# A change to a kernel

A Trainium2 kernel in raw Bass. Each change is traced through the code before it is run; then its result is given, and at the end why.

## The inputs

From the reference program:

~~~python
kernel_name = 'mk_adaln_ffn_d1_seqx_r4_e3c43f'
~~~

The reference program's inputs, by name, type and shape:

~~~text
x: float32 [16, 256, 512]
cond_2048: float32 [16, 512]
L0_cond_W_emb: float32 [512, 1024]
L0_cond_b_emb: float32 [1024]
L0_cond_g_norm: float32 [512]
L0_cond_W_qkv: float32 [512, 1536]
L0_cond_g_q: float32 [32]
L0_cond_g_k: float32 [32]
L0_cond_W_out: float32 [512, 512]
L0_ffn_w_fc: float32 [2048, 512]
L0_ffn_w_proj: float32 [512, 2048]
~~~

## The kernel

This version passes the check below. Parts that the changes do not touch are left out, as marked.

~~~python
from contextlib import ExitStack
import concourse.bass as bass
from concourse import mybir
F32 = mybir.dt.float32
F16 = mybir.dt.float16
BF16 = mybir.dt.bfloat16
ACT = mybir.ActivationFunctionType
ALU = mybir.AluOpType
AX = mybir.AxisListType.X
P = 128
B, N, D = 16, 256, 512
HEADS = 16
DH = D // HEADS
F = 4 * D
TT = N // P
KT = D // P
FT = F // P
HPG = P // DH
GROUPS = HEADS // HPG
QKV_W = 3 * D
EPS = 1e-6
LOGIT_SCALE = DH ** -0.5
UNITS = FT // 2
VW = DH + 1
MROW = 3 * DH
STACK_ROWS = MROW + 1
ROW_COPIES = 4
LO_Q, HI_Q, HI_K, LO_K = range(4)
# ... lines 29 to 32 left out
WQ_SCALE = 64.0
# ... lines 34 to 38 left out
BEHIND = 2
QKV = [[("qkv", n, k) for k in range(KT)] for n in range(4)]
V = [[("v", t, k) for k in range(KT)] for t in range(TT)]
PROJ0, PROJ1 = [[("proj", t, e) for e in range(UNITS)] for t in range(TT)]
FILLER = [QKV[1][0:2], QKV[1][2:4], PROJ1[0:2], PROJ1[2:4],
          PROJ1[4:5], QKV[2][0:2], QKV[2][2:4], PROJ1[5:6],
          QKV[3][0:2], QKV[3][2:4], PROJ1[6:7], PROJ1[7:8],
          V[0][0:3], PROJ0[0:2], V[0][3:4], []]
# ... lines 47 to 53 stand in the diff
FOLD_AT, RMS_AT, RS2_AT, STAT_AT, OUT1_AT = 11, 3, 12, 14, 14
HSQ_AT = {1: (0,), 2: (1,), 3: (2,), 4: (3,), 5: (4,), 6: (5,), 8: (6,), 9: (7,)}
# ... lines 56 to 69 stand in the diff
def nth(b, per, k):
    return b * per + k
def tile_no(t):
    return TT - t
def live(b):
    return b is not None and not (isinstance(b, int) and b < 0)
def stages(i):
    if not isinstance(i, int):
        return i - 2, i - 1, i, i + 1, i + 2
    return tuple(b if 0 <= b < B else None for b in range(i - 2, i + 3))
def first(b):
    return isinstance(b, int) and b == 0
# ... lines 82 to 88 left out
    _, ffn, att, qkv, pre = stages(i)
# ... lines 90 to 99 left out
def adaln_ffn_kernel(nc, x, xT, condT, w_emb, b_emb, g_norm, g_qk, w_qkv, w_out, w_fcT, w_projT, out):
    with ExitStack() as ctx:
        def sb(name, shape, dt=F32):
            return ctx.enter_context(nc.sbuf_tensor(name, shape, dt))
        def bank(name):
            return ctx.enter_context(nc.psum_tensor(name, [P, 512], F32))
        def sem(name):
            return ctx.enter_context(nc.semaphore(name))
        wq_hi = sb("wq_hi", [P, KT, QKV_W], F16)
        wq_lo = sb("wq_lo", [P, KT, QKV_W], F16)
# ... lines 110 to 113 left out
        ident = sb("ident", [P, P])
# ... lines 115 to 117 left out
        cond_sb = sb("cond_sb", [P, KT, B])
        bemb_sb = sb("bemb_sb", [P, 2 * KT])
# ... lines 120 to 122 left out
        mod_a = sb("mod_a", [P, KT, B])
        mod_s = sb("mod_s", [P, KT, B])
        cur_a = sb("cur_a", [P, KT])
# ... lines 126 to 133 stand in the diff
        colsum = sb("colsum", [P, D])
        xT_sb = sb("xT_sb", [P, KT, N])
        xtok = sb("xtok", [P, TT, D])
        xres = sb("xres", [P, TT, D])
        junk = sb("junk", [P, D], BF16)
# ... lines 139 to 164 left out
        xn1 = sb("xn1", [P, TT, D])
        yT_hi = sb("yT_hi", [P, KT, N], F16)
        yT_lo = sb("yT_lo", [P, KT, N], F16)
        hg = sb("hg", [P, UNITS, 512])
        hq = sb("hq", [P, UNITS, 512])
# ... lines 170 to 178 left out
        res = sb("res", [P, D])
        u = xT_sb
        emb_raw = stk[:, :, :, :].rearrange("p h a n -> p (h a n)").bitcast(F32)
# ... lines 182 to 196 stand in the diff
        YT = [T, FB[1]]
        SB = [bank("SA"), bank("SB")]
# ... lines 199 to 206 stand in the diff
        ld_xtok = sem("ld_xtok")
        ld_xres = sem("ld_xres")
        dma_m = sem("dma_m")
        dma_stk = [sem(f"dma_stk{j}") for j in range(HPG)]
        st_out = sem("st_out")
# ... lines 212 to 217 stand in the diff
        s_ones = sem("s_ones")
        wq_h = sem("wq_h")
        wq_l = sem("wq_l")
        wo_i = sem("wo_i")
        wo_h = sem("wo_h")
        s_abs = sem("s_abs")
# ... lines 224 to 231 stand in the diff
        fc_done = sem("fc_done")
        proj_done = sem("proj_done")
# ... lines 234 to 284 left out
        def run(engine, iteration, qkv_weights, first_weights, last_weights):
            iteration(-2)
            qkv_weights()
            iteration(-1)
            first_weights()
            iteration(0)
            last_weights()
            iteration(1)
            iteration(2)
            with engine.Fori(3, B - 2) as i:
                iteration(i)
            iteration(B - 2)
            iteration(B - 1)
            iteration(B)
            iteration(B + 1)
        def piece_bank(b, n):
# ... lines 301 to 324 stand in the diff
                                 ).then_inc(ld_ffn[k], 16)
            def iteration(i):
                late, ffn, att, qkv, pre = stages(i)
                if pre is not None:
# ... lines 329 to 346 stand in the diff
                if late is not None:
                    sp.wait_ge(out_r, nth(late, TT, TT))
                    sp.dma_start(out_t[late], xres[:, :, :]).then_inc(st_out, 16)
# ... lines 350 to 357 stand in the diff
                    if att is not None:
                        sp.wait_ge(s_done, nth(att, HEADS, HEADS))
                    else:
                        sp.wait_ge(emb_done, 1)
                    for j in range(HPG):
                        src, dst = slice(DH * j, DH * j + DH), slice(GROUPS * j, GROUPS * j + GROUPS)
                        for w in range(2):
                            sp.dma_start(stk[0:DH, dst, w, :], qkT[src, :, HI_Q + w, :]).then_inc(dma_stk[j], 16)
                        for c, first in ((1, LO_Q), (2, HI_Q)):
# ... lines 367 to 375 stand in the diff
            with sp.Fori(3, B - 2) as i:
                iteration(i)
            for i in range(B - 2, B + 2):
                iteration(i)
            sp.wait_ge(st_out, nth(B - 1, 16, 16))
        @block.gpsimd
        def _(pool):
            pool.memset(ident[:, :], 0.0).then_inc(c_id, 1)
            pool.wait_ge(c_id, 1)
            pool.affine_select(out=ident[:, :], in_=ident[:, :], compare_op=ALU.not_equal, fill=1.0, base=0,
                               pattern=[[-1, P]], channel_multiplier=1).then_inc(c_pool, 1)
# ... lines 387 to 416 stand in the diff
                    for t in range(TT):
# ... lines 418 to 441 left out
                for h in range(HEADS):
# ... lines 443 to 448 left out
                    if qkv is not None and h in square_at(qkv):
                        n = square_at(qkv)[h]
# ... lines 451 to 478 stand in the diff
                pe.wait_ge(s_tern, 8)
                pe.wait_ge(gelu_r, UNITS)
                for k in range(FT):
                    mm = pe.matmul(FB[0][:, :], ones16[:, :], proj_t[:, k, :], start=(k == 0), stop=(k == FT - 1))
                mm.then_inc(s_cs, 1)
            def split_mm(dst, x_hi, x_lo, w_hi, w_lo, first, last):
                pe.matmul(dst, x_hi, w_hi, start=first, stop=False)
                pe.matmul(dst, x_hi, w_lo, start=False, stop=False)
                return pe.matmul(dst, x_lo, w_hi, start=False, stop=last)
            def qkv_mm(dst, t, n, k):
                return split_mm(dst, xn_hi[:, k, t * P:(t + 1) * P], xn_lo[:, k, t * P:(t + 1) * P],
                                wq_hi[:, k, n * D:(n + 1) * D], wq_lo[:, k, n * D:(n + 1) * D],
                                k == 0, k == KT - 1)
            def iteration(i):
                late, ffn, att, qkv, pre = stages(i)
                def open_turn(use):
                    before = turn(i, use)
# ... lines 496 to 501 stand in the diff
                    if k == KT - 1:
                        mm.then_inc(vproj_done, 1)
                def second(b, t, e):
# ... lines 505 to 507 left out
                    for k in range(2 * e, 2 * e + 2):
# ... lines 509 to 511 left out
                        mm = pe.matmul(FB[t][:, :], hs[:, 1, k // 2, col:col + P], proj_t[:, k, :],
                                       start=False, stop=(k == FT - 1))
                    if e == UNITS - 1:
                        mm.then_inc(proj_done, 1)
                def y_turn(t):
# ... lines 517 to 523 left out
                    for k in range(KT):
                        mm = pe.transpose(YT[t][:, k * P:(k + 1) * P], xn1[:, t, k * P:(k + 1) * P], ident[:, :])
# ... lines 526 to 564 left out
                def values(h):
                    g, j = h // HPG, h % HPG
                    pe.wait_ge(plo_r, nth(att, HEADS, h + 1))
                    if h == 0:
                        pe.wait_ge(vlo_r, nth(att, TT, TT))
                    if j == 0 and (g > 0 or live(att - 1)):
                        pe.wait_ge(o_r, nth(att, GROUPS, g) if g else nth(att - 1, GROUPS, GROUPS))
                    for t in range(TT):
                        dst = PV[:, (t * HPG + j) * VW:(t * HPG + j + 1) * VW]
                        for k in range(TT):
                            ph = p_hi[:, h % (BEHIND + 1), k, t * P:(t + 1) * P]
                            pe.matmul(dst, ph, v_hi[:, k, h, :], start=(k == 0), stop=False)
                            pe.matmul(dst[:, 0:DH], ph, v_lo[:, k, h, :], start=False, stop=False)
                            mm = pe.matmul(dst, p_lo[:, h % (BEHIND + 1), k, t * P:(t + 1) * P], v_hi[:, k, h, :],
                                           start=False, stop=(k == TT - 1))
                    mm.then_inc(pv_done, 1)
                def heads_turn(g):
                    pe.wait_ge(o_r, nth(att, GROUPS, g + 1))
                    open_turn(("heads", g))
                    for t in range(TT):
                        mm = pe.transpose(T[:, t * P:(t + 1) * P], o_sb[:, g % 2, t, :], ident[:, :])
                    mm.then_inc(turned, 1)
                def between(item):
                    kind, n, c = item
                    if kind == "qkv" and qkv is not None:
# ... lines 590 to 600 stand in the diff
                                pe.wait_ge(max_r, nth(att, HEADS, HEADS))
                        mm = qkv_mm(piece_bank(qkv, n)[:, :], t, w, c)
                        if c == KT - 1:
                            mm.then_inc(qk_done, 1)
                    if kind == "proj" and ffn is not None:
                        if isinstance(ffn, int) and ffn == 0:
                            if n == 1:
                                pe.wait_ge(s_tern, 8)
                            else:
                                pe.wait_ge(s_cs, 2)
                        second(ffn, n, c)
                    if kind == "v" and qkv is not None:
                        value_proj(n, c)
# ... lines 614 to 647 left out
                for n in range(UNITS):
                    if ffn is not None:
# ... lines 650 to 655 left out
                        for m in range(2):
                            dst = FB[(n + 1) % 2][:, m * N:(m + 1) * N]
                            for k in range(KT):
                                w = fc_t[:, k, (2 * n + m) * P:(2 * n + m + 1) * P]
                                pe.matmul(dst, w, yT_hi[:, k, :], start=(k == 0), stop=False)
                                mm = pe.matmul(dst, w, yT_lo[:, k, :], start=False, stop=(k == KT - 1))
                        mm.then_inc(fc_done, 1)
                    if att is not None and n == 1:
                        group_max(3)
                    if n == MAX_TURN_UNIT and att is not None:
                        pe.wait_ge(max_r, nth(att, HEADS, HEADS))
                        open_turn(("max", 0))
                        for t in range(TT):
                            mm = pe.transpose(T[0:HEADS, t * P:(t + 1) * P], rowmax[:, t, :], ident[:, :])
                        mm.then_inc(turned, 1)
                for item in QKV[0]:
                    between(item)
                for h in range(HEADS):
                    if att is not None:
                        scores(h)
                    if isinstance(i, int) and i == 0 and h == PROJ_SUM_AT:
# ... lines 677 to 682 stand in the diff
                        values(h - BEHIND)
                    kind, n = TURN_AT.get(h, (None, 0))
                    if kind == "piece" and qkv is not None:
                        pe.wait_ge(qkn_r, nth(qkv, 4, n + 1))
                        open_turn(("piece", n))
                        for k in range(KT):
                            mm = pe.transpose(T[:, k * P:(k + 1) * P], qkn[:, n % 2, k * P:(k + 1) * P], ident[:, :])
                        mm.then_inc(turned, 1)
                    if kind == "rms" and pre is not None:
                        pe.wait_ge(rx_r, nth(pre, 1, 1))
                        open_turn(("rms", 0))
                        for t in range(TT):
                            mm = pe.matmul(T[:, t * P:(t + 1) * P], rx[:, t:t + 1].to_broadcast([P, P]),
                                           ident[:, :], start=True, stop=True)
                        mm.then_inc(turned, 1)
                    if kind == "heads" and att is not None:
                        heads_turn(n)
                    if kind == "stats" and ffn is not None:
                        pe.wait_ge(fold_r, nth(ffn, 1, 1))
                        open_turn(("stats", 0))
                        for s in range(2):
                            for t in range(TT):
                                mm = pe.matmul(T[:, s * TT + t:s * TT + t + 1], accf[:, s, t * P:(t + 1) * P],
                                               ones[:, 0:1], start=True, stop=True)
# ... lines 707 to 731 stand in the diff
                    act.wait_ge(cur_s_r, nth(qkv, 1, 1))
# ... lines 733 to 735 left out
                    for k in range(KT):
                        act.activation(xn_hi[:, k, :], u[:, k, :], ACT.Identity, bias=cur_s[:, k:k + 1]
                                       ).then_inc(xhi_r, 1)
                if ffn is not None:
                    for t in range(TT):
                        act.wait_ge(nb1_r, nth(ffn, TT, t + 1))
                        act.activation(xn1[:, t, :], SB[t][:, :], ACT.Identity, bias=nb1[:, t:t + 1],
                                       scale=rs1[:, t:t + 1]).then_inc(xn1_r, 1)
# ... lines 744 to 750 left out
                if pre is not None:
# ... lines 752 to 754 left out
                    for t in range(TT):
                        if t or live(pre - 1):
                            act.wait_ge(ssx_r, nth(pre, TT, t) if t else nth(pre - 1, TT, TT))
                        act.activation(junk[:, :], xtok[:, t, :], ACT.Square, accum_out=ssx[:, t:t + 1]
# ... lines 759 to 767 stand in the diff
                            act.wait_ge(hlo_r, nth(ffn - 1, UNITS, UNITS))
                            act.wait_ge(sumh_r, nth(ffn - 1, UNITS - 1, UNITS - 1))
                        act.activation(hg[:, n, :], FB[(n + 1) % 2][:, :], ACT.Gelu, scale=g_fc16[:, 0:1]
# ... lines 771 to 774 left out
                        act.activation(hs[:, 0, n, :], hg[:, n, :], ACT.Identity, scale=g_inv[:, 0:1]
# ... lines 776 to 778 left out
                for h in range(HEADS):
                    if isinstance(i, int) and i == -1 and WO_AT.get(h) == "hi":
# ... lines 781 to 790 stand in the diff
                        act.activation(src, src, ACT.Exp, scale=LOGIT_SCALE).then_inc(p32_r, 1)
# ... lines 792 to 797 left out
                                       ).then_inc(phi_r, 1)
# ... lines 799 to 804 stand in the diff
                        if n >= 2 or live(qkv - 1):
                            act.wait_ge(ssq_r, nth(qkv, 4, n - 1) if n >= 2 else nth(qkv - 1, 4, 3 + n))
# ... lines 807 to 812 stand in the diff
                        act.wait_ge(turned, turn(i, ("piece", n)) + 1)
# ... lines 814 to 816 left out
                        act.activation(qkT[:, :, (HI_Q, HI_K)[w], t * P:(t + 1) * P], T[:, :].rearrange("p (k n) -> p k n", k=KT),
                                       ACT.Identity, scale=g_k[:, 0:1] if w else 1.0).then_inc(qkhi_r, 1)
# ... lines 819 to 826 left out
            def square_hidden(b, n):
                if live(b - 1) and n == 0:
                    act.wait_ge(sumq_r, nth(b - 1, UNITS - 1, UNITS - 1))
                act.activation(hq[:, n, :], hg[:, n, :], ACT.Square).then_inc(hsq_r, 1)
            def value_hi(b, t):
# ... lines 832 to 834 left out
                act.activation(v_hi[:, t, :, 0:DH], QB[t][:, :].rearrange("p (h d) -> p h d", h=HEADS),
                               ACT.Copy, scale=V_SCALE / QKV_SCALE).then_inc(vhi_r, 1)
# ... lines 837 to 842 left out
            run(act, iteration, qkv_weights, nothing, lambda: act.wait_ge(s_gam, 7))
        @block.vector
        def _(dve):
            dve.wait_ge(ld_const, 64)
# ... lines 847 to 878 stand in the diff
                dve.wait_ge(s_gam, 2 * w + 1)
# ... lines 880 to 889 stand in the diff
                    dve.wait_ge(ld_wo, 16)
                    for k in range(KT):
                        blk = wo_raw[:, k * D + k * P:k * D + (k + 1) * P]
                        dve.tensor_tensor(blk, blk, ident[:, :], ALU.add).then_inc(wo_i, 1)
                if step == "lo":
                    dve.wait_ge(wo_h, 1)
                    dve.scalar_tensor_tensor(wo_lo[:, :, :].rearrange("p k n -> p (k n)"), wo_raw, WO_SCALE,
                                             wo_hi[:, :, :].rearrange("p k n -> p (k n)"), ALU.mult, ALU.subtract
                                             ).then_inc(wo_h, 1)
            def proj_magnitude():
                magnitude(1)
                dve.tensor_scalar(g_fc16[:, :], gam[:, 0:1], 1.0 / XN_SCALE, None, ALU.mult).then_inc(s_gam, 1)
                dve.reciprocal(g_inv[:, :], gam[:, 0:1]).then_inc(s_gam, 1)
# ... lines 903 to 911 stand in the diff
                    dve.wait_ge(cur_s_r, nth(b, 1, 1))
                dve.wait_ge(xhi_r, nth(b, KT, k + 1))
                dve.scalar_tensor_tensor(xn_lo[:, k, :], u[:, k, :], cur_s[:, k:k + 1], xn_hi[:, k, :],
                                         ALU.add, ALU.subtract).then_inc(xlo_r, 1)
            def value_lo(b, t):
                dve.wait_ge(vhi_r, nth(b, TT, t + 1))
                dve.scalar_tensor_tensor(v_lo[:, t, :, :], QB[t][:, :].rearrange("p (h d) -> p h d", h=HEADS),
                                         V_SCALE / QKV_SCALE, v_hi[:, t, :, 0:DH], ALU.mult, ALU.subtract).then_inc(vlo_r, 1)
# ... lines 920 to 927 left out
            def norm_stats(b, t):
                dve.wait_ge(y_done, nth(b, TT, t + 1))
                dve.bn_stats(bn[:, t, :], SB[t][:, :]).then_inc(bn_r, 1)
                dve.wait_ge(c_pool, C_POOL)
# ... lines 932 to 972 left out
            def iteration(i):
# ... lines 974 to 1008 left out
                        input_lo(qkv, k)
# ... lines 1010 to 1017 stand in the diff
                        if live(att - 1):
                            dve.wait_ge(dma_m, nth(att - 1, 16, 16))
                        dve.tensor_scalar(mrow[0:HEADS, :], T[0:HEADS, 0:N], -1.0, None, ALU.mult
                                          ).then_inc(unturned, 1)
                    if ffn is not None:
                        dve.wait_ge(hhi_r, nth(ffn, UNITS, n + 1))
                        dve.scalar_tensor_tensor(hs[:, 1, n, :], hg[:, n, :], g_inv[:, 0:1], hs[:, 0, n, :],
                                                 ALU.mult, ALU.subtract).then_inc(hlo_r, 1)
                    if n == MSX_UNIT and pre is not None:
                        dve.wait_ge(ssx_r, nth(pre, TT, TT))
                        dve.tensor_scalar(msx[:, :], ssx[:, :], 1.0 / D, EPS, ALU.mult, ALU.add).then_inc(msx_r, 1)
                if late is not None:
                    residual(late, 0)
                for h in range(HEADS):
                    if att is not None:
# ... lines 1033 to 1036 left out
                        dve.tensor_tensor(p_lo[:, h % (BEHIND + 1), :, :],
                                          SB[h % 2][:, :].rearrange("p (k n) -> p k n", k=TT),
# ... lines 1039 to 1044 stand in the diff
                        ternary(1, PROJ_AT[h])
                    if isinstance(i, int) and i == 1 and h == COLSUM_AT:
                        dve.wait_ge(s_cs, 1)
                        dve.tensor_copy(colsum[:, :], FB[0][:, :]).then_inc(s_cs, 1)
# ... lines 1049 to 1051 left out
                    if qkv is not None and h in square_at(qkv):
# ... lines 1053 to 1056 left out
                        dve.tensor_reduce(ssq[:, n % 2, :], sq[:, n % 2, :, :], AX, ALU.add).then_inc(ssq_r, 1)
# ... lines 1058 to 1084 left out
                    if kind == "stats" and ffn is not None:
# ... lines 1086 to 1088 left out
                        dve.tensor_scalar(st[:, :, :].rearrange("p s t -> p (s t)"), T[:, 0:2 * TT], 1.0 / F, None,
                                          ALU.mult).then_inc(unturned, 1)
                        dve.wait_ge(unturned, turn(i, ("stats", 0)) + 1)
                        dve.tensor_tensor(st2[:, :], st[:, 0, :], st[:, 0, :], ALU.mult).then_inc(st2_r, 1)
# ... lines 1093 to 1100 left out
                    if h == STAT_AT and ffn is not None:
                        dve.wait_ge(rs2_r, nth(ffn, 1, 1))
                        dve.tensor_scalar(c1[:, :], st[:, 0, :], g_inv[:, 0:1], None, ALU.mult).then_inc(c_r, 1)
                        dve.tensor_scalar(c2[:, :], rs2[:, :], g_both[:, 0:1], None, ALU.mult).then_inc(c_r, 1)
# ... lines 1105 to 1110 left out
                    value_lo(qkv, 0)
                if att is not None:
# ... lines 1113 to 1119 stand in the diff
    import concourse.bacc as bacc
    from concourse.bass_utils import run_bass_kernel_spmd
# ... lines 1122 to 1145 left out
~~~

## The check

Each version is built for the chip and then run in the instruction-level simulator with its race detector on. The run must end, and the outputs must be finite and agree with the reference within bounds. A version can fail by a data race, a semaphore race, a deadlock, NaN or inf, wrong values, a read of memory that it has not written, or a refusal by the build. The simulator fills memory that was never written with NaN and refuses most reads of bytes that still belong to an earlier tile.

## Change 1, to the kernel above

~~~diff
--- before.py
+++ after.py
@@ -47,7 +47,7 @@
 END = V[1][0:1] + [HEADS - 2] + V[1][1:2] + [HEADS - 1] + V[1][2:4]
 SQUARE_AT = {0: 0, 2: 1, 7: 2, 10: 3}
 NORM_AT = {3: 0, 5: 1, 9: 2, 12: 3}
-FIRST_FILLER = {0: QKV[1], 1: QKV[2], 2: QKV[3], 5: V[0][0:2], 6: V[0][2:4]}
+FIRST_FILLER = {0: QKV[1], 1: QKV[2], 2: QKV[3], 5: V[0][0:2], 6: V[0][2:4], 9: V[1][0:2], 10: V[1][2:4]}
 FIRST_SQUARE_AT, FIRST_NORM_AT = {0: 0, 1: 1, 4: 2, 6: 3}, {3: 0, 5: 1, 7: 2, 9: 3}
 TURN_AT = {4: ("piece", 0), 6: ("heads", 0), 7: ("piece", 1), 8: ("rms", 0), 10: ("heads", 1),
            11: ("piece", 2), 12: ("stats", 0), 13: ("piece", 3), 14: ("heads", 2)}
@@ -56,14 +56,14 @@
 SUMS_BEFORE = {0: [("h", n) for n in range(1, 6)], 7: [("h", 6), ("h", 7)] + [("q", n) for n in range(1, 5)],
                10: [("q", n) for n in range(5, 8)]}
 SUMS_AFTER_LOW = 5
-WO_AT = {1: "add", 2: "hi", 8: "lo"}
-FC_ABS_AT = {5: 2, 8: 3, 11: 0, 14: 1}
-PROJ_ABS_AT = {0: 0, 2: 1, 4: 3}
-PROJ_LAST_ABS_AT, PROJ_SUM_AT = 1, 3
-FC_AT = {0: 0, 2: 1, 4: 2, 6: 3}
-VECTOR_LOWS = [(0, 1), (0, 3)]
-POOL_LOWS = [(0, 0), (0, 2), (1, 3), (1, 0), (1, 1), (1, 2)]
-PROJ_AT, PROJ_LOW_AT = {7: 3, 11: 0, 15: 1}, {4: 3, 8: 0, 12: 1}
+MAGIC = 1.5 * 2.0 ** 23
+WO_AT = {9: "add", 10: "hi", 14: "lo"}
+FC_ABS_AT, FC_SUM_AT = {0: 1, 2: 2, 5: 3}, 12
+FC_ROUND_UNIT = {0: 0, 1: 1, 2: 2, 3: 3}
+PROJ_ABS_UNIT, PROJ_ABS_AT, PROJ_SUM_AT = {4: 0, 5: 1}, {1: 2, 3: 3}, 5
+PROJ_ROUND_AT = {7: 0, 9: 1, 11: 2, 13: 3}
+FC_AT, PROJ_AT = {1: 0, 2: 1, 5: 2, 6: 3}, {8: 0, 10: 1, 12: 2, 14: 3}
+WQ_LOW_UNIT = 2
 COLSUM_AT = 1
 def place(h):
     return h % HPG * GROUPS + h // HPG
@@ -126,8 +126,9 @@
         cur_s = sb("cur_s", [P, KT])
         parts = sb("parts", [P, 2, 4])
         gam = sb("gam", [P, 2])
-        thr = sb("thr", [P, 2])
-        nthr = sb("nthr", [P, 2])
+        den = sb("den", [P, 2])
+        inv = sb("inv", [P, 2])
+        magic = sb("magic", [P, 1])
         g_fc16 = sb("g_fc16", [P, 1])
         g_inv = sb("g_inv", [P, 1])
         g_both = sb("g_both", [P, 1])
@@ -182,15 +183,12 @@
         fc_raw = fc_t[:, :, :].rearrange("p k n -> p (k n)").bitcast(F32)
         hs_raw = hs[:, :, :, :].rearrange("p a u n -> p (a u n)").bitcast(F32)
         proj_raw = proj_t[:, :, :].rearrange("p k n -> p (k n)").bitcast(F32)
-        hg_raw = hg[:, 0:4, :].rearrange("p u n -> p (u n)")
-        wq_raw = [buf[:, k * QKV_W:(k + 1) * QKV_W] for buf in (fc_raw, hs_raw) for k in range(2)]
-        wo_raw = hg_raw
-        ffn_raw = [[hs_raw[:, 0:F], hs_raw[:, F:2 * F], proj_raw[:, 0:F], proj_raw[:, F:2 * F]],
-                   [hs_raw[:, 0:F], hs_raw[:, F:2 * F], hg_raw, proj_raw[:, 0:F]]]
-        PROJ_ORDER = (3, 0, 1, 2)
-        low = [buf[:, :, :].rearrange("p k n -> p (k n)").bitcast(F16)[:, 0:F] for buf in (xn1, xres)]
-        def chunk_no(w, k):
-            return 4 * w + (k if w == 0 else PROJ_ORDER.index(k))
+        hg_raw = hg[:, :, :].rearrange("p u n -> p (u n)")
+        hq_raw = hq[:, :, :].rearrange("p u n -> p (u n)")
+        wq_raw = [fc_raw[:, 0:F], fc_raw[:, F:2 * F], hs_raw[:, 0:F]]
+        wo_raw = hg_raw[:, F:2 * F]
+        ffn_raw = [[proj_raw[:, 0:F], proj_raw[:, F:2 * F], hs_raw[:, F:2 * F], hg_raw[:, 0:F]],
+                   [hq_raw[:, 0:F], hq_raw[:, F:2 * F], hs_raw[:, 0:F], hg_raw[:, F:2 * F]]]
         QB = [bank("QA"), bank("QB")]
         T = bank("T")
         FB = [bank("F0"), bank("F1")]
@@ -199,8 +197,8 @@
         PV = bank("PV")
         MB = [[FB[1], PV, QB[0], QB[1]]] * 2 + [[SB[0], PV, QB[0], QB[1]]] * 2
         ld_const = sem("ld_const")
-        ld_emb = sem("ld_emb")
-        ld_wq = [sem(f"ld_wq{k}") for k in range(KT)]
+        ld_emb = [sem(f"ld_emb{k}") for k in range(KT)]
+        ld_wq = [sem(f"ld_wq{w}") for w in range(3)]
         ld_wo = sem("ld_wo")
         ld_ffn = [sem(f"ld_ffn{k}") for k in range(4)]
         ld_xT = sem("ld_xT")
@@ -212,6 +210,8 @@
         c_id = sem("c_id")
         c_pool = sem("c_pool")
         emb_done = sem("emb_done")
+        emb_copied = sem("emb_copied")
+        emb_turned = sem("emb_turned")
         s_bemb = sem("s_bemb")
         s_mod = sem("s_mod")
         s_gk = sem("s_gk")
@@ -224,8 +224,8 @@
         s_tot = sem("s_tot")
         s_gam = sem("s_gam")
         s_thr = sem("s_thr")
-        s_lt = sem("s_lt")
-        s_lt_v = sem("s_lt_v")
+        s_round = sem("s_round")
+        s_cut = sem("s_cut")
         s_tern = sem("s_tern")
         s_cs = sem("s_cs")
         y_done = sem("y_done")
@@ -301,24 +301,23 @@
             return SB[n - 2] if first(b) and n >= 2 else QB[n % 2]
         def nothing():
             pass
-        C_POOL = 6
+        C_POOL = 7
         block = ctx.enter_context(nc.Block())
         @block.sync
         def _(sp):
             for dst, src in ((cond_sb[:, :, :], condT.rearrange("(k p) b -> p k b", p=P)),
                              (bemb_sb[:, :], b_emb), (gn_sb[:, :], g_norm), (gqk_sb[:, :], g_qk)):
                 sp.dma_start(dst, src).then_inc(ld_const, 16)
-            sp.dma_start(emb_raw.rearrange("p (k n) -> p k n", k=KT),
-                         w_emb.rearrange("(k p) n -> p k n", p=P)).then_inc(ld_emb, 16)
-            def ffn_weights(ks):
+            for k in range(KT):
+                sp.dma_start(emb_raw[:, k * 2 * D:(k + 1) * 2 * D], w_emb[k * P:(k + 1) * P, :]).then_inc(ld_emb[k], 16)
+            def fc_weights(ks):
                 for k in ks:
-                    if k < 2:
-                        sp.wait_ge(wq_l, KT)
                     sp.dma_start(ffn_raw[0][k], w_fcT[k * P:(k + 1) * P, :]).then_inc(ld_ffn[k], 16)
-            def proj_weights():
-                for k in (0, 1, 3, 2):
-                    sp.wait_ge(s_tern, (1, 2, 2, 3)[k])
+            def proj_weights(ks):
+                for k in ks:
                     if k == 2:
+                        sp.wait_ge(wq_l, 3)
+                    if k == 3:
                         sp.wait_ge(wo_h, 2)
                     sp.dma_start(ffn_raw[1][k].rearrange("p (k n) -> p k n", k=KT),
                                  w_projT[k * KT * P:(k + 1) * KT * P, :].rearrange("(k p) n -> p k n", p=P)
@@ -329,18 +328,17 @@
                     if live(pre - 1):
                         sp.wait_ge(ssx_r, nth(pre - 1, TT, TT))
                     sp.dma_start(xtok[:, :, :], x_t[pre]).then_inc(ld_xtok, 16)
-                if isinstance(i, int) and i == 0:
-                    proj_weights()
                 if isinstance(i, int) and i == -1:
-                    sp.dma_start(wo_raw.rearrange("p (k n) -> p k n", k=KT),
-                                 w_out.rearrange("(k p) n -> p k n", p=P)).then_inc(ld_wo, 16)
-                    ffn_weights((2, 3))
+                    fc_weights((0, 1))
                 if pre is not None:
                     if live(pre - 1):
                         sp.wait_ge(xlo_r, nth(pre - 1, KT, KT))
                     sp.dma_start(xT_sb[:, :, :], xT[pre]).then_inc(ld_xT, 16)
                 if isinstance(i, int) and i == -1:
-                    ffn_weights((0, 1))
+                    fc_weights((2, 3))
+                    sp.dma_start(wo_raw.rearrange("p (k n) -> p k n", k=KT),
+                                 w_out.rearrange("(k p) n -> p k n", p=P)).then_inc(ld_wo, 16)
+                    proj_weights((0, 1, 2))
                 if att is not None:
                     sp.wait_ge(unturned, turn(i, ("max", 0)) + 1)
                     sp.dma_start(stk[MROW:MROW + 1, :, 0, :], mrow[0:HEADS, :]).then_inc(dma_m, 16)
@@ -350,8 +348,6 @@
                 if ffn is not None:
                     if live(ffn - 1):
                         sp.wait_ge(st_out, nth(ffn - 1, 16, 16))
-                    else:
-                        sp.wait_ge(s_tern, 8)
                     sp.dma_start(xres[:, :, :], x_t[ffn]).then_inc(ld_xres, 16)
                 if qkv is not None:
                     sp.wait_ge(unturned, turn(i, ("piece", 3)) + 1)
@@ -367,9 +363,11 @@
                             sp.dma_start(stk[DH * c:DH * c + DH, dst, :, :], qkT[src, :, first:first + 3:2, :]
                                          ).then_inc(dma_stk[j], 16)
             iteration(-2)
-            for k in range(KT):
-                sp.dma_start(wq_raw[k], w_qkv[k * P:(k + 1) * P, :]).then_inc(ld_wq[k], 16)
+            for w in range(3):
+                sp.dma_start(wq_raw[w].rearrange("p (k n) -> p k n", k=KT),
+                             w_qkv[:, w * D:(w + 1) * D].rearrange("(k p) n -> p k n", p=P)).then_inc(ld_wq[w], 16)
             iteration(-1)
+            proj_weights((3,))
             iteration(0)
             iteration(1)
             iteration(2)
@@ -387,30 +385,14 @@
             pool.memset(ones[:, :], 1.0).then_inc(c_pool, 1)
             pool.memset(ones16[:, :], 1.0).then_inc(c_pool, 1)
             pool.memset(half[:, :], -0.5).then_inc(c_pool, 1)
+            pool.memset(magic[:, :], MAGIC).then_inc(c_pool, 1)
             pool.memset(sq[:, :, :, DH:DH + 1], EPS * QKV_SCALE ** 2).then_inc(c_pool, 1)
             pool.memset(v_hi[:, :, :, DH:VW], 1.0).then_inc(c_pool, 1)
             pool.wait_ge(c_pool, C_POOL)
-            def last_weights():
-                for w, k in POOL_LOWS:
-                    if w == 1 and k not in PROJ_LOW_AT.values():
-                        below(1, k)
             def first_weights():
                 pool.wait_ge(emb_done, 1)
                 pool.wait_ge(rqk_r, 4)
                 pool.memset(stk[MROW:STACK_ROWS, :, 1, :], 1.0).then_inc(s_ones, 1)
-                for w, k in POOL_LOWS:
-                    if w == 0:
-                        below(0, k)
-            def below(w, k):
-                done = chunk_no(w, k)
-                pool.wait_ge(ld_ffn[k], 16 * (w + 1))
-                if (w, k) == POOL_LOWS[0]:
-                    pool.wait_ge(s_ones, 1)
-                if (w, k) == POOL_LOWS[0] or done == 4:
-                    pool.wait_ge(s_thr, 2 * (w + 1))
-                if done >= 2:
-                    pool.wait_ge(s_tern, done - 1)
-                pool.tensor_scalar(low[done % 2], ffn_raw[w][k], nthr[:, w:w + 1], None, ALU.is_lt).then_inc(s_lt, 1)
             def iteration(i):
                 late, ffn, att, qkv, pre = stages(i)
                 if ffn is not None:
@@ -451,28 +433,30 @@
                         pool.wait_ge(ssq_r, nth(qkv, 4, n + 1))
                         pool.tensor_tensor(rqk[:, n % 2, :], ssq[:, n % 2, :], half[:, :], ALU.pow
                                            ).then_inc(rqk_r, 1)
-                    if isinstance(i, int) and i == 0 and h in PROJ_LOW_AT:
-                        below(1, PROJ_LOW_AT[h])
                     if h == RMS_AT and pre is not None:
                         pool.wait_ge(msx_r, nth(pre, 1, 1))
                         pool.tensor_tensor(rx[:, :], msx[:, :], half[:, 0:TT], ALU.pow).then_inc(rx_r, 1)
                     if h == RS2_AT and ffn is not None:
                         pool.wait_ge(var2_r, nth(ffn, 1, 1))
                         pool.tensor_tensor(rs2[:, :], var2[:, :], half[:, 0:TT], ALU.pow).then_inc(rs2_r, 1)
-            run(pool, iteration, nothing, first_weights, last_weights)
+            run(pool, iteration, nothing, first_weights, nothing)
         @block.tensor
         def _(pe):
             pe.wait_ge(c_pool, C_POOL)
             pe.wait_ge(ld_const, 64)
-            pe.wait_ge(ld_emb, 16)
             w_emb_sb = emb_raw.rearrange("p (k n) -> p k n", k=KT)
+            for k in range(KT):
+                pe.wait_ge(ld_emb[k], 16)
+                for n in range(2):
+                    mm = pe.matmul(FB[n][0:B, :], cond_sb[:, k, :], w_emb_sb[:, k, n * D:(n + 1) * D],
+                                   start=(k == 0), stop=(k == KT - 1))
+            mm.then_inc(emb_done, 1)
+            pe.wait_ge(emb_copied, 2)
             for m in range(2 * KT):
-                for k in range(KT):
-                    mm = pe.matmul(FB[0][:, m * B:(m + 1) * B], w_emb_sb[:, k, m * P:(m + 1) * P],
-                                   cond_sb[:, k, :], start=(k == 0), stop=(k == KT - 1))
-            mm.then_inc(emb_done, 1)
+                mm = pe.transpose(PV[:, m * B:(m + 1) * B], xn1[0:B, m // KT, m % KT * P:(m % KT + 1) * P],
+                                  ident[0:B, 0:B])
+            mm.then_inc(emb_turned, 1)
             def weight_sums(w):
-                pe.wait_ge(s_mod, 2 * KT)
                 pe.wait_ge(s_abs, 4 * (w + 1))
                 pe.matmul(FB[w][:, 0:4], ones[:, :], parts[:, w, :], start=True, stop=True).then_inc(s_tot, 1)
             def column_sums():
@@ -496,6 +480,8 @@
                     if not (isinstance(before, int) and before == 0):
                         pe.wait_ge(unturned, before)
                 def value_proj(t, k):
+                    if k == 0 and first(qkv):
+                        pe.wait_ge(wq_l, 3)
                     if k == 0:
                         pe.wait_ge(qkn_r, nth(qkv, 4, (1 if first(qkv) else 3) + t))
                     mm = qkv_mm(QB[t][:, :], t, 2, k)
@@ -590,11 +576,9 @@
                         t, w = PIECES[n]
                         if n == 0 and c == 0:
                             pe.wait_ge(xlo_r, nth(qkv, KT, KT))
-                            if isinstance(qkv, int) and qkv == 0:
-                                pe.wait_ge(wq_l, KT)
                         if c == 0:
                             if first(qkv):
-                                pass
+                                pe.wait_ge(wq_l, w + 1)
                             elif n >= 2:
                                 pe.wait_ge(qkn_r, nth(qkv, 4, n - 1))
                             elif att is not None:
@@ -677,6 +661,8 @@
                         weight_sums(1)
                     if isinstance(i, int) and i == 1 and h == COLSUM_AT:
                         column_sums()
+                    if isinstance(i, int) and i == -1 and h == FC_SUM_AT:
+                        weight_sums(0)
                     for item in filler(i, h):
                         between(item)
                     if att is not None and h >= BEHIND:
@@ -707,25 +693,31 @@
                         mm.then_inc(turned, 1)
                 for item in END:
                     if isinstance(item, tuple):
-                        between(item)
+                        if not first(qkv):
+                            between(item)
                     elif att is not None:
                         values(item)
                 if att is not None:
                     heads_turn(GROUPS - 1)
-            run(pe, iteration, nothing, lambda: weight_sums(0), nothing)
+            run(pe, iteration, nothing, nothing, nothing)
         @block.scalar
         def _(act):
             def qkv_weights():
-                for k in range(KT):
-                    act.wait_ge(ld_wq[k], 16)
-                    act.activation(wq_hi[:, k, :], wq_raw[k], ACT.Identity, scale=WQ_SCALE).then_inc(wq_h, 1)
+                for w in range(3):
+                    act.wait_ge(ld_wq[w], 16)
+                    act.activation(wq_hi[:, :, w * D:(w + 1) * D], wq_raw[w].rearrange("p (k n) -> p k n", k=KT),
+                                   ACT.Identity, scale=WQ_SCALE).then_inc(wq_h, 1)
             def magnitudes(w, k):
-                n = 4 * w + ((2, 3, 0, 1), (0, 1, 3, 2))[w][k]
                 act.wait_ge(ld_ffn[k], 16 * (w + 1))
-                if n:
-                    act.wait_ge(s_abs, n)
+                if w or k:
+                    act.wait_ge(s_abs, 4 * w + k)
                 act.activation(acc[:, :, :].rearrange("p s n -> p (s n)").bitcast(BF16), ffn_raw[w][k], ACT.Abs,
                                accum_out=parts[:, w, k:k + 1]).then_inc(s_abs, 1)
+            def rounded(w, k):
+                act.wait_ge(s_thr, 2 * (w + 1))
+                act.wait_ge(s_abs, 4 * w + 4)
+                act.activation(ffn_raw[w][k], ffn_raw[w][k], ACT.Identity, bias=magic[:, 0:1],
+                               scale=inv[:, w:w + 1]).then_inc(s_round, 1)
             def iteration(i):
                 late, ffn, att, qkv, pre = stages(i)
                 if qkv is not None:
@@ -759,9 +751,13 @@
                                        ).then_inc(ssx_r, 1)
                 if ffn is not None:
                     act.preload_act_table(ACT.Gelu)
+                if isinstance(i, int) and i == -1:
+                    magnitudes(0, 0)
                 for n in range(UNITS):
-                    if isinstance(i, int) and i == 0 and n in PROJ_ABS_AT:
-                        magnitudes(1, PROJ_ABS_AT[n])
+                    if isinstance(i, int) and i == 0 and n in FC_ROUND_UNIT:
+                        rounded(0, FC_ROUND_UNIT[n])
+                    if isinstance(i, int) and i == 0 and n in PROJ_ABS_UNIT:
+                        magnitudes(1, PROJ_ABS_UNIT[n])
                     if ffn is not None:
                         act.wait_ge(fc_done, nth(ffn, UNITS, n + 1))
                         if live(ffn - 1) and n == 0:
@@ -781,10 +777,6 @@
                         act.wait_ge(wo_i, KT)
                         act.activation(wo_hi[:, :, :].rearrange("p k n -> p (k n)"), wo_raw, ACT.Identity,
                                        scale=WO_SCALE).then_inc(wo_h, 1)
-                    if isinstance(i, int) and i == -1 and h in FC_ABS_AT:
-                        magnitudes(0, FC_ABS_AT[h])
-                    if isinstance(i, int) and i == 0 and h == PROJ_LAST_ABS_AT:
-                        magnitudes(1, 2)
                     if att is not None:
                         act.wait_ge(s_done, nth(att, HEADS, h + 1))
                         src = SB[h % 2][:, :]
@@ -799,6 +791,10 @@
                         if ffn is not None:
                             for n in HSQ_AT.get(h, ()):
                                 square_hidden(ffn, n)
+                    if isinstance(i, int) and i == 0 and h in PROJ_ABS_AT:
+                        magnitudes(1, PROJ_ABS_AT[h])
+                    if isinstance(i, int) and i == 0 and h in PROJ_ROUND_AT:
+                        rounded(1, PROJ_ROUND_AT[h])
                     if qkv is not None and h in square_at(qkv):
                         n = square_at(qkv)[h]
                         act.wait_ge(qk_done, nth(qkv, 4, n + 1))
@@ -807,6 +803,8 @@
                         act.activation(sq[:, n % 2, :, 0:DH],
                                        piece_bank(qkv, n)[:, :].rearrange("p (h d) -> p h d", h=HEADS),
                                        ACT.Square, scale=DH ** -0.5).then_inc(qsq_r, 1)
+                    if isinstance(i, int) and i == -1 and h in FC_ABS_AT:
+                        magnitudes(0, FC_ABS_AT[h])
                     kind, n = TURN_AT.get(h, (None, 0))
                     if kind == "piece" and qkv is not None:
                         t, w = PIECES[n]
@@ -847,32 +845,29 @@
             dve.wait_ge(c_pool, C_POOL)
             dve.tensor_tensor(g_k[:, :], gqk_sb[:, 0:1], gqk_sb[:, 1:2], ALU.mult).then_inc(s_gk, 1)
             dve.tensor_scalar(bemb_sb[:, 0:KT], bemb_sb[:, 0:KT], 1.0, None, ALU.add).then_inc(s_bemb, 1)
+            dve.wait_ge(emb_done, 1)
+            for n in range(2):
+                dve.tensor_copy(xn1[0:B, n, :], FB[n][0:B, :]).then_inc(emb_copied, 1)
+            dve.wait_ge(s_bemb, 1)
+            dve.wait_ge(emb_turned, 1)
             for k in range(KT):
-                dve.wait_ge(wq_h, k + 1)
-                dve.scalar_tensor_tensor(wq_lo[:, k, :], wq_raw[k], WQ_SCALE, wq_hi[:, k, :], ALU.mult, ALU.subtract
-                                         ).then_inc(wq_l, 1)
-            dve.wait_ge(s_bemb, 1)
-            dve.wait_ge(emb_done, 1)
-            for k in range(KT):
-                dve.tensor_scalar(mod_a[:, k, :], FB[0][:, k * B:(k + 1) * B], bemb_sb[:, k:k + 1],
+                dve.tensor_scalar(mod_a[:, k, :], PV[:, k * B:(k + 1) * B], bemb_sb[:, k:k + 1],
                                   gn_sb[:, k:k + 1], ALU.add, ALU.mult).then_inc(s_mod, 1)
-                dve.tensor_scalar(mod_s[:, k, :], FB[0][:, (KT + k) * B:(KT + k + 1) * B],
+                dve.tensor_scalar(mod_s[:, k, :], PV[:, (KT + k) * B:(KT + k + 1) * B],
                                   bemb_sb[:, KT + k:KT + k + 1], None, ALU.add).then_inc(s_mod, 1)
             dve.wait_ge(s_mod, 2 * KT)
+            def wq_low(w):
+                dve.wait_ge(wq_h, w + 1)
+                dve.scalar_tensor_tensor(wq_lo[:, :, w * D:(w + 1) * D], wq_raw[w].rearrange("p (k n) -> p k n", k=KT),
+                                         WQ_SCALE, wq_hi[:, :, w * D:(w + 1) * D], ALU.mult, ALU.subtract
+                                         ).then_inc(wq_l, 1)
+            wq_low(0)
             def ternary(w, k):
-                done = chunk_no(w, k)
                 dst = fc_t[:, k, :] if w == 0 else proj_t[:, 4 * k:4 * k + 4, :].rearrange("p k n -> p (k n)")
-                if (w, k) in VECTOR_LOWS:
-                    dve.wait_ge(ld_ffn[k], 16 * (w + 1))
-                    if done >= 2:
-                        dve.wait_ge(s_tern, done - 1)
-                    dve.tensor_scalar(low[done % 2], ffn_raw[w][k], nthr[:, w:w + 1], None, ALU.is_lt
-                                      ).then_inc(s_lt_v, 1)
-                    dve.wait_ge(s_lt_v, VECTOR_LOWS.index((w, k)) + 1)
-                else:
-                    dve.wait_ge(s_lt, POOL_LOWS.index((w, k)) + 1)
-                dve.scalar_tensor_tensor(dst, ffn_raw[w][k], thr[:, w:w + 1], low[done % 2], ALU.is_gt,
-                                         ALU.subtract).then_inc(s_tern, 1)
+                dve.wait_ge(s_round, 4 * w + k + 1)
+                dve.tensor_scalar(dst, ffn_raw[w][k], MAGIC, 1.0, ALU.subtract, ALU.min).then_inc(s_cut, 1)
+                dve.wait_ge(s_cut, 4 * w + k + 1)
+                dve.tensor_scalar(dst, dst, -1.0, None, ALU.max).then_inc(s_tern, 1)
             def magnitude(w):
                 dve.wait_ge(s_tot, w + 1)
                 dve.tensor_reduce(gam[:, w:w + 1], FB[w][:, 0:4], AX, ALU.add).then_inc(s_gam, 1)
@@ -880,10 +875,9 @@
                 dve.tensor_scalar(gam[:, w:w + 1], gam[:, w:w + 1], 1.0 / (D * F), None, ALU.mult
                                   ).then_inc(s_gam, 1)
                 dve.wait_ge(s_gam, 2 * w + 2)
-                dve.tensor_scalar(thr[:, w:w + 1], gam[:, w:w + 1], EPS, 0.5, ALU.add, ALU.mult
-                                  ).then_inc(s_thr, 1)
+                dve.tensor_scalar(den[:, w:w + 1], gam[:, w:w + 1], EPS, None, ALU.add).then_inc(s_thr, 1)
                 dve.wait_ge(s_thr, 2 * w + 1)
-                dve.tensor_scalar(nthr[:, w:w + 1], thr[:, w:w + 1], -1.0, None, ALU.mult).then_inc(s_thr, 1)
+                dve.reciprocal(inv[:, w:w + 1], den[:, w:w + 1]).then_inc(s_thr, 1)
                 dve.wait_ge(s_thr, 2 * w + 2)
             def out_weights(step):
                 if step == "add":
@@ -903,9 +897,6 @@
                 dve.scalar_tensor_tensor(g_both[:, :], gam[:, 0:1], -1.0, gam[:, 1:2], ALU.mult, ALU.mult
                                          ).then_inc(s_gam, 1)
             def last_weights():
-                for k in PROJ_ORDER:
-                    if k not in PROJ_AT.values():
-                        ternary(1, k)
                 dve.wait_ge(s_gam, 7)
             def input_lo(b, k):
                 if k == 0:
@@ -1010,8 +1001,9 @@
                 if late is not None:
                     result(late, 0)
                 for n in range(UNITS):
-                    if isinstance(i, int) and i == 0 and n in FC_AT:
-                        ternary(0, FC_AT[n])
+                    if isinstance(i, int) and i == -1 and n == WQ_LOW_UNIT:
+                        wq_low(1)
+                        wq_low(2)
                     maxes(MAX_BEFORE_LOW[n])
                     if n == MAX_TURN_UNIT and att is not None:
                         dve.wait_ge(turned, turn(i, ("max", 0)) + 1)
@@ -1039,6 +1031,10 @@
                                           p_hi[:, h % (BEHIND + 1), :, :], ALU.subtract).then_inc(plo_r, 1)
                     if isinstance(i, int) and i == -1 and h in WO_AT:
                         out_weights(WO_AT[h])
+                    if isinstance(i, int) and i == -1 and h == FC_SUM_AT:
+                        magnitude(0)
+                    if isinstance(i, int) and i == 0 and h in FC_AT:
+                        ternary(0, FC_AT[h])
                     if isinstance(i, int) and i == 0 and h == PROJ_SUM_AT:
                         proj_magnitude()
                     if isinstance(i, int) and i == 0 and h in PROJ_AT:
@@ -1113,7 +1109,7 @@
                     heads_lo(att, GROUPS - 1)
                 if qkv is not None:
                     value_lo(qkv, 1)
-            run(dve, iteration, nothing, lambda: magnitude(0), last_weights)
+            run(dve, iteration, nothing, nothing, last_weights)
 def kernel(x, cond_2048, L0_cond_W_emb, L0_cond_b_emb, L0_cond_g_norm, L0_cond_W_qkv, L0_cond_g_q, L0_cond_g_k,
            L0_cond_W_out, L0_ffn_w_fc, L0_ffn_w_proj):
     import numpy as np
~~~

### Trace

1. Hunks in order.
- Tables: `FIRST_FILLER` gains V[1] at 9 and 10; new `FC_ABS_AT`, `FC_ROUND_UNIT`, `PROJ_ABS_UNIT`, `PROJ_ROUND_AT`, `FC_AT`, `PROJ_AT`; `MAGIC`.
- Buffers: `thr`/`nthr` become `den`/`inv`/`magic`.
- Staging: `wq_raw` has three chunks by column; `wo_raw` is the upper half of hg; `ffn_raw[1]` lives in hq, hs and hg; `low` and `chunk_no` go.
- Semaphores: `ld_emb[k]`, `ld_wq[w]` (3), `emb_copied`, `emb_turned`, `s_round`, `s_cut`.
- sync: fc and proj loads are moved; the `s_tern` waits in front of the proj loads and the xres load go.
- gpsimd: one more memset, `below` goes. `C_POOL` becomes 7.
- tensor: embedding computed as [16, 512] rows and transposed into PV; `wq_l` waits per column block; `weight_sums(0)` at h=12.
- scalar: `qkv_weights` by w, `magnitudes` reordered, new `rounded`.
- vector: `wq_low`, new `ternary`, reciprocal in `magnitude`.

2. Embedding. The matmul has lhsT `cond_sb[:, k, :]` [128,16] and rhs [128,512], giving FB[n][0:16, 0:512], which is 2 KiB and one bank. The two groups, n=0 and n=1, lie in different banks, so neither `start` clears the other. The vector engine waits for `emb_done` and copies to xn1 rows 0:16; the tensor engine waits for `emb_copied` 2 and then transposes [16,128] with `ident[0:B, 0:B]` into PV columns m*16, 128 columns in all. The vector engine reads PV after `emb_turned` 1. `weight_sums` no longer waits for `s_mod`, but it needed that only for FB[0], whose reader is now finished at `emb_copied` 2. That closes.

3. C_POOL. The hunk adds one increment and raises the constant from 6 to 7. `magic` is read by the scalar engine after `s_thr`, which the vector engine raises after its own `c_pool` wait. Ordered.

4. wq. Column block w holds 4*512 = 2048 floats per partition, equal to F. Blocks 0 and 1 lie in fc_raw, block 2 in hs_raw[0:F]. `wq_low(0)` precedes iteration -2; `wq_low(1)` and `wq_low(2)` run at unit 2 of iteration -1. On the tensor engine, each piece of batch 0 waits for `wq_l` w+1, and values wait for 3. The vector engine's unit 2 comes before its h loop, and what it needs is `wq_h` 3, raised before iteration -1. No cycle shows.

5. First-batch values. V[1] is issued at h=9 and 10 and is skipped in END through `if not first(qkv)`. It needs `qkn_r` 2, and piece 1 is normalised at h=5. Each of the four k is issued once. It closes.

6. Ternary arithmetic. `rounded` gives w*inv + 1.5*2^23 in fp32, so the fraction is rounded to an integer; subtracting MAGIC is exact. Min 1 and max -1 then give -1, 0 or 1, the values of the old comparison apart from values at the threshold. `s_cut` reaches 4w+k+1 in the order k=0..3, w=0 then w=1, matching `FC_AT` 1,2,5,6 and `PROJ_AT` 8,10,12,14. `s_round` has the same order on the scalar engine: units 0 to 3, then h 7,9,11,13.

7. Overlap of destinations. `ternary(1,0)` writes proj_t[0:4], which lies in `ffn_raw[0][0]`. That chunk is last read by `ternary(0,0)` at h=1, whose read is covered by the `s_cut` wait. fc_t receives results over wq_raw[0] and [1], read by both engines in iteration -1 or earlier. hq and hg are first written by the FFN of batch 0 in iteration 1, after `s_cut` 8 was waited for on the vector engine and after the xn1 chain. xres no longer holds `low`, so its removed wait protected nothing that remains.

8. `magnitudes` order. For w=0: k=0 before the units of iteration -1, then h=0,2,5 give 1,2,3. For w=1: units 4,5 give 0,1 and h=1,3 give 2,3. `s_abs` waits of 4w+k fit. The tensor engine's `weight_sums(0)` at h=12 waits for 4, and the scalar engine reaches that at h=5.

9. Removed waits before the proj loads. Formerly `sp.wait_ge(s_tern, (1, 2, 2, 3)[k])` stood in front of every proj load. An `s_tern` count implies that the fc chunk in question had been loaded and consumed. Both loads increment the same `ld_ffn[k]`. Does another wait replace it?

10. The sync queue in iteration -1 now runs: fc_weights((0,1)); `wait_ge(xlo_r, nth(0, 4, 4))`; the xT load; fc_weights((2,3)); wo; then proj 0 and 1 without a wait, and proj 2 after `wq_l` 3. Does `xlo_r` 4 imply that the fc load of chunk 0 is complete? It is raised by `input_lo`, which needs `xhi_r` from the scalar engine. Those activations precede `magnitudes(0, 0)`, the first instruction that waits for `ld_ffn[0]`. So it implies nothing about `ld_ffn[0]`. `wq_l` 3 depends on `ld_wq` and `wq_h`, and on nothing behind a wait for `ld_ffn`; it does not cover chunk 2 either.

11. Values for `ld_ffn[0]`: fc chunk 0 adds 16 on completion and proj chunk 0 adds another 16. Both can be in flight while the scalar engine waits in `act.wait_ge(ld_ffn[k], 16 * (w + 1))` for 16. The destinations differ (proj_raw[0:F] and hq_raw[0:F]), so no write overlap makes this safe or unsafe; the semaphore is the question. Each DMA posts its 16 as separate +1s from its engines. The Trainium skill's DMA page states that completion is not FIFO per issuing engine, and that two DMAs in flight sharing one semaphore can let such a wait pass early, on the other's increments. For example, 9 increments from fc and 7 from proj reach 16 while fc rows are missing.

12. Chunks 1 and 2 have the same shape. For chunk 1 no wait at all separates its two loads that depends on its data. For chunk 3 `wo_h` 2 comes from the vector engine at h=14, after `magnitude(0)` at h=12, which needs `s_tot` and `s_abs` 4; all four fc chunks are then loaded. Only chunk 3 is safe.

13. Could the consumer be protected elsewhere? The 16-wait is the only guard between the fc DMA and the Abs read. `rounded(0,k)` relies on it through `s_abs`. The split of `ld_emb` and `ld_wq` into one semaphore per chunk does not extend to `ld_ffn`.

14. Weighing. Staging spaces, banks and arithmetic hold in the printed lines. The fault met first is the wait for 16 on `ld_ffn[0]` in iteration -1, which increments of both the fc and proj loads can meet; it stands in the program order whatever the timing, though a particular timing may still give right data. The unordered read of fc bytes follows from that same wait. The forecast is a semaphore race on `ld_ffn[k]` for k = 0, 1 or 2.

Verdict before the run: it fails with a semaphore race (chance of passing: 14 in 100).

### Result

The version failed with a semaphore race.

~~~text
SemaphoreRace: SP (I-74) increments semaphore 109:ld_ffn0 from 16 to 32 and is not ordered after Activation (I-5043)'s wait for it >= 16, which can be met by SP (I-67) (incremented it to 16) and also by this update: on hardware the wait may pass after either.
~~~

## Trying a fix

Step 11 found it, for ld_ffn0: I-67 is the fc load that takes it to 16, I-74 the proj load that takes it to 32, and I-5043 the Abs wait for 16. Step 12's chunks 1 and 2 share it. Each load needs its own semaphore.

~~~diff
--- before.py
+++ after.py
@@ -201,5 +201,5 @@
         ld_wq = [sem(f"ld_wq{w}") for w in range(3)]
         ld_wo = sem("ld_wo")
-        ld_ffn = [sem(f"ld_ffn{k}") for k in range(4)]
+        ld_ffn = [[sem(f"ld_ffn{w}_{k}") for k in range(4)] for w in range(2)]
         ld_xT = sem("ld_xT")
         ld_xtok = sem("ld_xtok")
@@ -313,5 +313,5 @@
             def fc_weights(ks):
                 for k in ks:
-                    sp.dma_start(ffn_raw[0][k], w_fcT[k * P:(k + 1) * P, :]).then_inc(ld_ffn[k], 16)
+                    sp.dma_start(ffn_raw[0][k], w_fcT[k * P:(k + 1) * P, :]).then_inc(ld_ffn[0][k], 16)
             def proj_weights(ks):
                 for k in ks:
@@ -322,5 +322,5 @@
                     sp.dma_start(ffn_raw[1][k].rearrange("p (k n) -> p k n", k=KT),
                                  w_projT[k * KT * P:(k + 1) * KT * P, :].rearrange("(k p) n -> p k n", p=P)
-                                 ).then_inc(ld_ffn[k], 16)
+                                 ).then_inc(ld_ffn[1][k], 16)
             def iteration(i):
                 late, ffn, att, qkv, pre = stages(i)
@@ -709,5 +709,5 @@
                                    ACT.Identity, scale=WQ_SCALE).then_inc(wq_h, 1)
             def magnitudes(w, k):
-                act.wait_ge(ld_ffn[k], 16 * (w + 1))
+                act.wait_ge(ld_ffn[w][k], 16)
                 if w or k:
                     act.wait_ge(s_abs, 4 * w + k)
~~~

Each ld_ffn semaphore now receives one load's 16 and is waited for at 16, so no proj increment can meet the fc wait, and the early issue of the proj loads stays. Four more semaphores are taken, which likely fits. A left-out use of ld_ffn would break the build, and a second fault in the staging or the left-out lines could still show. The printed orders for hq, hs and hg hold, so a pass is likely. Chance of passing: 86 in 100.

The patched version passed the check.

The run confirms that the program passes with a semaphore for each of the eight loads; it was not run on a chip. The patch cures the fault, adds no order and keeps the early proj loads, at the price of four more semaphores. Chunks 1 and 2 were never reported and no run changed their semaphores alone, so they rest on the trace. Chunk 3 needed no change, since `wo_h` 2 already separates its loads.

## Why change 1 failed

The deciding rule is the one for a wait for at least a count: an uncounted increment that could meet it in place of a counted one is safe only when it is ordered after the wait, or after the increments that the wait counted. Here the proj increment is ordered after neither.

In the earlier passing kernel any `s_tern` count followed `s_thr`, `s_tot` and `s_abs` 4, hence the scalar engine's four waits for the fc loads. On a chip the Abs sum could read fc bytes not yet landed and spoil `gam`; the Trainium skill's DMA page reports such stale reads on trn2.

The trace in hindsight. The forecast was right. Steps 10 and 11 decided it, and both hold. Step 12 rightly excepts chunk 3.

Step 9 is false in part: "the fc chunk in question had been loaded and consumed". For chunk 3 the old wait was 3, while `ternary(0, 3)` is the fourth increment of `s_tern`. Loading was implied, through `s_abs` 4, but not that last use.

Step 13 is false in a detail: "The split of `ld_emb` and `ld_wq` into one semaphore per chunk". Only `ld_emb` was split. `ld_wq` had one semaphore per chunk before the change too, four then and three now. `ld_ffn` also had one per chunk number; the trouble is that the fc and proj loads of one number share it.

To carry over. When loads are moved earlier and the waits before them go, check each semaphore that two DMAs increment: the second's increments must be ordered after each wait for the first one's 16, or after the first one's 16 increments themselves; failing both, a semaphore for each load cures it, as here.
